# A change to a kernel

A Trainium2 kernel in raw Bass. Each change is traced through the code before it is run; then its result is given, and at the end why.

## The inputs

From the reference program:

~~~python
kernel_name = 'mk_macaron_d1_jaxref_r8_b28879'
_drawn_inputs = setup_inputs
def setup_inputs(seed: int=0):
    np.random.seed(seed)
    _w = jnp.asarray
    def _L0_attn_setup():
        import jax, jax.numpy as jnp
        import numpy as np
        D_MODEL = 256
        D_HEAD = 128
        N_HEADS = 16
        D_LATENT = 64
        B = 2
        S = 256
        key = jax.random.key(seed)
        ks = jax.random.split(key, 6)
        sc = 0.02
        return {'x': jax.random.normal(ks[0], (B, S, D_MODEL), jnp.float32), 'W_down': jax.random.normal(ks[1], (D_LATENT, D_MODEL), jnp.float32) * sc, 'W_uk': jax.random.normal(ks[2], (N_HEADS * D_HEAD, D_LATENT), jnp.float32) * sc, 'W_uv': jax.random.normal(ks[3], (N_HEADS * D_HEAD, D_LATENT), jnp.float32) * sc, 'W_q': jax.random.normal(ks[4], (N_HEADS * D_HEAD, D_MODEL), jnp.float32) * sc, 'W_o': jax.random.normal(ks[5], (D_MODEL, N_HEADS * D_HEAD), jnp.float32) * sc}
    _L0_attn_in = _L0_attn_setup()
    def _L0_ffn_setup():
        import jax, jax.numpy as jnp
        import numpy as np
        import math
        NUM_EXPERTS = 12
        TOP_K = 2
        CAP_FACTOR = 1.25
        key = jax.random.key(seed)
        k0, k1, k2, k3, k4 = jax.random.split(key, 5)
        B, S, H, F = (4, 512, 256, 32)
        hidden_states = jax.random.normal(k0, (B, S, H), jnp.float32)
        gate_w = jax.random.normal(k1, (NUM_EXPERTS, H), jnp.float32) * 0.02
        w1 = jax.random.normal(k2, (NUM_EXPERTS, F, H), jnp.float32) * 0.02
        w2 = jax.random.normal(k3, (NUM_EXPERTS, H, F), jnp.float32) * 0.02
        w3 = jax.random.normal(k4, (NUM_EXPERTS, F, H), jnp.float32) * 0.02
        return dict(hidden_states=hidden_states, gate_w=gate_w, w1=w1, w2=w2, w3=w3)
    _L0_ffn_in = _L0_ffn_setup()
    _d = {'L0_attn_x': _L0_attn_in['x'], 'L0_attn_W_down': _L0_attn_in['W_down'], 'L0_attn_W_uk': _L0_attn_in['W_uk'], 'L0_attn_W_uv': _L0_attn_in['W_uv'], 'L0_attn_W_q': _L0_attn_in['W_q'], 'L0_attn_W_o': _L0_attn_in['W_o'], 'L0_ffn_gate_w': _L0_ffn_in['gate_w'], 'L0_ffn_w1': _L0_ffn_in['w1'], 'L0_ffn_w2': _L0_ffn_in['w2'], 'L0_ffn_w3': _L0_ffn_in['w3']}
    _x0 = _d['L0_attn_x']
    _d['L0_attn_x'] = jax.random.normal(jax.random.fold_in(jax.random.key(seed), 1), (2, 512, 256), dtype=_x0.dtype)
    del _x0
    return _d
def setup_inputs(seed=0):
    import zlib
    import numpy as np
    out = dict(_drawn_inputs(seed))
    spreads = {}
    factors = {'L0_attn_W_down': 7.206,
     'L0_attn_W_uk': 8.0,
     'L0_attn_W_uv': 6.324,
     'L0_attn_W_q': 8.0,
     'L0_attn_W_o': 6.436,
     'L0_ffn_gate_w': 8.0,
     'L0_ffn_w1': 8.0,
     'L0_ffn_w2': 8.0,
     'L0_ffn_w3': 8.0}
    for name, (base, spread) in spreads.items():
        noise = np.random.default_rng([zlib.crc32(name.encode()), seed]).standard_normal(out[name].shape)
        drawn = base * np.exp(spread * noise) if base else spread * noise
        out[name] = jnp.asarray(drawn.astype(out[name].dtype))
    for name, factor in factors.items():
        out[name] = (out[name] * factor).astype(out[name].dtype)
    return out
~~~

## The kernel

This version passes the check below. Parts that the changes do not touch are left out, as marked.

~~~python
import concourse.bass as bass
from concourse import mybir
from contextlib import ExitStack
def bass_macaron_moe_mla_moe(
    nc: bass.Bass,
    x_in: bass.AP,
    W_down: bass.AP,
    W_uk: bass.AP,
    W_uv: bass.AP,
    W_q: bass.AP,
    W_o: bass.AP,
    gate_w: bass.AP,
    w1: bass.AP,
    w2: bass.AP,
    w3: bass.AP,
    out: bass.AP,
):
    F32 = mybir.dt.float32
    BF16 = mybir.dt.bfloat16
    FP16 = mybir.dt.float16
    I32 = mybir.dt.int32
    ALU = mybir.AluOpType
    ACT = mybir.ActivationFunctionType
    AX = mybir.AxisListType
    P = 128
    B, SEQ, D = x_in.shape
    T = B * SEQ
    NB = T // P
    SB = SEQ // P
    DC = D // P
    HALF = T // 2
    HB = HALF // P
    E, F, _ = w1.shape
    EF = E * F
    FC = EF // P
    EPC = P // F
    CAP = -(-T * 5 // (E * 4))
    LAT = W_down.shape[0]
    H = W_uk.shape[0] // P
    NP = H // 2
    SCALE = 1.0 / float(P) ** 0.5
    EPS = 1e-5
    HUGE = 1.5e38
    HEAD_UNITS = [[(0, 2, 0), (0, 0, 3 * P)], [(0, 3, 0)], [(0, 1, 0), (1, 1, 2 * P)],
                  [(1, 2, 0), (1, 0, 3 * P)], [(1, 3, 0)]]
    HU = len(HEAD_UNITS)
    UNITS = 2 * HU
    SEQ_DONE = {2: 0, 4: 1}
    SCORE_BANK = [0, 1, 2, 0, 1, 2, 0, 1, 2, 1]
    HELD_BY = [-4, -1, -2, 0, 1, 2, 3, 4, 5, 7]
    x_d = x_in.rearrange("b s d -> (b s) d").rearrange("(n p) d -> p n d", p=P)
    out_d = out.rearrange("b s d -> (b s) d").rearrange("(n p) d -> p n d", p=P)
    ctx = ExitStack()
    with ctx:
        def sb(name, shape, dt):
            return ctx.enter_context(nc.sbuf_tensor(name, shape, dt))
        def sem(name):
            return ctx.enter_context(nc.semaphore(name))
# ... lines 59 to 61 left out
        onesb = sb("onesb", [P, P], BF16)
# ... lines 63 to 66 left out
        X = sb("X", [P, NB, D], F32)
        xn = sb("xn", [P, NB, D], F32)
        xT = sb("xT", [P, DC, T], F32)
        xT_hi = sb("xT_hi", [P, DC, T], FP16)
# ... lines 71 to 99 left out
        w3n = sb("w3n", [P, FC, D], F32)
# ... lines 101 to 103 left out
        gateT = sb("gateT", [P, DC, E], F32)
# ... lines 105 to 127 left out
        nmax = sb("nmax", [P, UNITS, 2], F32)
        rsum = sb("rsum", [P, B, SB], F32)
        cst = sb("cst", [P, B, SB, LAT], F32)
        bank = [ctx.enter_context(nc.psum_tensor(f"bank{i}", [P, 512], F32)) for i in range(8)]
        ld = {n: sem(f"ld_{n}") for n in ("x0", "x1", "gate", "w1", "w3", "w2", "wd", "wq", "wuk", "wuv", "wo")}
        consts = sem("consts")
        const_step = sem("const_step")
        var_ready = [sem(f"var_ready{i}") for i in range(3)]
        std_ready = [sem(f"std_ready{i}") for i in range(3)]
        xn_ready = [sem(f"xn_ready{i}") for i in range(3)]
        xT_ps = [sem(f"xT_ps{i}") for i in range(3)]
        xT_32 = [sem(f"xT_32_{i}") for i in range(2)]
        xThi_ready = [sem(f"xThi_ready{i}") for i in range(3)]
        xTlo_ready = [sem(f"xTlo_ready{i}") for i in range(3)]
        lg_ps = [sem(f"lg_ps{i}") for i in range(2)]
# ... lines 143 to 150 left out
        z_ready = [sem(f"z_ready{i}") for i in range(2)]
# ... lines 152 to 156 left out
        hTlo_dve = [sem(f"hTlo_dve{i}") for i in range(2)]
        y_ps = [sem(f"y_ps{i}") for i in range(2)]
        x_added = [sem(f"x_added{i}") for i in range(3)]
        w_ps = sem("w_ps")
        w_hi = sem("w_hi")
        w_lo = sem("w_lo")
        m_ps = sem("m_ps")
        m_hi = sem("m_hi")
        m_lo = sem("m_lo")
        woT_ps = sem("woT_ps")
        woT_ready = sem("woT_ready")
        n_ps = sem("n_ps")
        n_hi = sem("n_hi")
# ... lines 170 to 197 left out
        def weight_splits():
            for n, wT in enumerate((w1T, w3T)):
                for c in range(DC):
                    yield bank[2 * n + c][:, 0:EF], [t[:, c, :] for t in wT]
            yield bank[4][:, 0:2 * D], [t[:, 0:2, :].rearrange("p j d -> p (j d)") for t in w2T]
            yield bank[5][:, 0:D], [t[:, 2, :] for t in w2T]
            src = bank[5][:, D:D + DC * LAT].rearrange("p (c l) -> p c l", c=DC)
            yield src.unsqueeze(2).to_broadcast([P, DC, 2, LAT]), [t[:, :, :, :] for t in wdT]
        N_W = 2 * DC + 3
        GATE_AT = D + DC * LAT
        def tokens(t):
            return slice(t * HALF, (t + 1) * HALF)
        def blk(n):
            return slice(n * P, (n + 1) * P)
        def beyond(i, j):
            return isinstance(i, int) and i * UNITS + j >= NP * UNITS
        @block.sync
        def _(sp):
            sp.dma_start(X[:, 0:HB, :], x_d[:, 0:HB, :]).then_inc(ld["x0"], 16)
            sp.dma_start(X[:, HB:NB, :], x_d[:, HB:NB, :]).then_inc(ld["x1"], 16)
            sp.dma_start(gaten[:, :], gate_w).then_inc(ld["gate"], 16)
            for c in range(DC):
                sp.dma_start(w2n[:, c, :].rearrange("p (e f) -> p e f", e=E),
                             w2[:, blk(c), :].rearrange("e p f -> p e f")).then_inc(ld["w2"], 16)
            sp.dma_start(wdn[:, :], W_down).then_inc(ld["wd"], 16)
            sp.dma_start(wq, W_q.rearrange("(h p) d -> p h d", p=P)).then_inc(ld["wq"], 16)
            sp.dma_start(wuk[:, :, :], W_uk.rearrange("(h p) l -> p h l", p=P)).then_inc(ld["wuk"], 16)
            sp.dma_start(wo, W_o.rearrange("(c p) n -> p c n", p=P)).then_inc(ld["wo"], 16)
            sp.dma_start(wuv[:, :, :], W_uv.rearrange("(h p) l -> p h l", p=P)).then_inc(ld["wuv"], 16)
            sp.wait_ge(woT_ready, 8)
            with sp.Fori(0, NP) as i:
                for t in range(2):
                    sp.wait_ge(u_lo, i * 2 + (t + 1))
                    for side in range(2):
                        for part in range(2):
                            sp.dma_start(uc[LAT * part:LAT * (part + 1), bass.ds(i * 2 + side, 1), tokens(t)],
                                         stage[LAT * side:LAT * (side + 1), 0, part:part + 1, tokens(t)]).then_inc(u_moved[t], 16)
            for n in range(NB):
                sp.wait_ge(x_added[2], n + 1)
                sp.dma_start(out_d[:, n, :], X[:, n, :]).then_inc(stored, 16)
            sp.wait_ge(stored, 16 * NB)
        @block.gpsimd
        def _(pool):
            nc.gpsimd.memset(ident[:, :], 0.0)
            nc.gpsimd.memset(tri[:, :], 1.0)
            nc.gpsimd.memset(onesb[:, :], 1.0)
            nc.gpsimd.memset(maskneg[:, :], 0.0)
            nc.gpsimd.memset(sel[:, :, :], 0.0)
            nc.gpsimd.memset(lat[:, :, LAT:LAT + 1], 1.0)
            nc.gpsimd.iota(rank_i[:, :, :], pattern=[[0, NB], [-1, E]], base=E, channel_multiplier=0).then_inc(const_step, 1)
            pool.wait_ge(const_step, 1)
            nc.gpsimd.affine_select(out=ident[:, :], in_=ident[:, :], compare_op=ALU.not_equal, fill=1.0,
                                    base=0, pattern=[[-1, P]], channel_multiplier=1)
            nc.gpsimd.affine_select(out=tri[:, :], in_=tri[:, :], compare_op=ALU.is_ge, fill=0.0,
                                    base=0, pattern=[[1, P]], channel_multiplier=-1)
            nc.gpsimd.affine_select(out=maskneg[:, :], in_=maskneg[:, :], compare_op=ALU.is_ge, fill=-1e30,
                                    base=0, pattern=[[-1, P]], channel_multiplier=1)
            nc.gpsimd.tensor_copy(rank[:, :, :], rank_i[:, :, :])
            nc.gpsimd.affine_select(out=sel[:, :, :], in_=sel[:, :, :], compare_op=ALU.not_equal, fill=1.0,
                                    base=0, pattern=[[EPC, FC], [1, EPC], [0, F]], channel_multiplier=-1).then_inc(const_step, 1)
            pool.wait_ge(const_step, 2)
            nc.gpsimd.tensor_copy(identb[:, :], ident[:, :])
            nc.gpsimd.affine_select(out=sel[:, :, :], in_=sel[:, :, :], compare_op=ALU.not_equal, fill=1.0,
                                    base=E, pattern=[[EPC, FC], [1, EPC], [0, F]], channel_multiplier=-1).then_inc(consts, 1)
            def ffn(L):
                k = 0
                for t in range(2):
                    for c in range(DC):
                        k += 1
                        pool.wait_ge(xThi_ready[2 * L], k)
                        nc.gpsimd.tensor_tensor(xT_lo[:, c, tokens(t)], xT[:, c, tokens(t)], xT_hi[:, c, tokens(t)],
                                                ALU.subtract).then_inc(xTlo_ready[2 * L], 1)
                for s in range(0, 2 * FC, 2):
                    t, j = divmod(s, FC)
                    pool.wait_ge(hThi_ready[L], s + 1)
                    nc.gpsimd.tensor_tensor(hT_lo[:, j, tokens(t)], g[:, j, tokens(t)], hT_hi[:, j, tokens(t)],
                                            ALU.subtract).then_inc(hTlo_pool[L], 1)
            ffn(0)
            pool.wait_ge(n_hi, 4)
            with pool.Fori(0, H - 1) as h:
                for b in range(B):
                    pool.wait_ge(ctx_free, h * B + (B + b + 1))
                    nc.gpsimd.tensor_copy(c_hi[:, SB * b:SB * (b + 1), bass.ts(h, LAT)], cst[:, b, :, :]).then_inc(chi_ready, 1)
                    pool.wait_ge(chi_ready, h * B + (b + 1))
                    nc.gpsimd.tensor_tensor(c_lo[:, SB * b:SB * (b + 1), bass.ts(h, LAT)], cst[:, b, :, :],
                                            c_hi[:, SB * b:SB * (b + 1), bass.ts(h, LAT)], ALU.subtract).then_inc(clo_ready, 1)
            ffn(1)
        @block.scalar
        def _(act):
            act.dma_start(w1n[:, :, :], w1.rearrange("e f d -> (e f) d").rearrange("(j p) d -> p j d", p=P)).then_inc(ld["w1"], 16)
            act.dma_start(w3n[:, :, :], w3.rearrange("e f d -> (e f) d").rearrange("(j p) d -> p j d", p=P)).then_inc(ld["w3"], 16)
            def layernorm_std(i, t):
                act.wait_ge(var_ready[i], t + 1)
                half = slice(t * HB, (t + 1) * HB)
                nc.scalar.activation(std[:, half], ve[:, half], ACT.Sqrt).then_inc(std_ready[i], 1)
            def split_xT(L, t):
                for c in range(DC):
                    act.wait_ge(xT_32[L], DC * t + c + 1)
                    nc.scalar.copy(xT_hi[:, c, tokens(t)], xT[:, c, tokens(t)]).then_inc(xThi_ready[2 * L], 1)
            def ffn(L):
                def copy_h1(s):
                    act.wait_ge(h_ps[L], s + 1)
                    if s >= 2:
                        act.wait_ge(z_ready[L], s - 1)
                    nc.scalar.copy(h1c[:, s % 2, :], bank[2 * (s % 2)][:, :]).then_inc(h1_ready[L], 1)
                def silu(s):
                    t, j = divmod(s, FC)
                    act.wait_ge(z_ready[L], s + 1)
                    nc.scalar.activation(g[:, j, tokens(t)], g[:, j, tokens(t)], ACT.Silu).then_inc(silu_ready[L], 1)
                def split_h(s):
                    t, j = divmod(s, FC)
                    act.wait_ge(hw_ready[L], s + 1)
                    nc.scalar.copy(hT_hi[:, j, tokens(t)], g[:, j, tokens(t)]).then_inc(hThi_ready[L], 1)
                copy_h1(0)
                copy_h1(1)
                split_xT(L, 1)
                silu(0)
                silu(1)
                act.wait_ge(dlt_ready[L], 1)
                nc.scalar.activation(e2[:, :], dlt[:, :], ACT.Exp).then_inc(e2_ready[L], 1)
                for s in range(2, 2 * FC - 1):
                    copy_h1(s)
                    if s > 2:
                        silu(s - 1)
                split_h(0)
                copy_h1(5)
                silu(4)
                split_h(1)
                silu(5)
                for s in range(2, 2 * FC):
                    split_h(s)
            layernorm_std(0, 0)
            for k, (src, dst) in enumerate(weight_splits()):
                act.wait_ge(w_ps, N_W if k >= N_W - 2 else k + 1)
                nc.scalar.copy(dst[0], src).then_inc(w_hi, 1)
                if k == 2 * DC - 1:
                    split_xT(0, 0)
                    layernorm_std(0, 1)
            ffn(0)
            for k in range(4):
                act.wait_ge(m_ps, k + 1)
                c, hg = divmod(k, 2)
                nc.scalar.activation(Mq[0][:, c, 8 * hg:8 * hg + 8, :].rearrange("p h l -> p (h l)"), bank[4 + k][:, :],
                                     ACT.Copy, scale=SCALE).then_inc(m_hi, 1)
            layernorm_std(1, 0)
            layernorm_std(1, 1)
            for k in range(8):
                act.wait_ge(woT_ps, k + 1)
                nc.scalar.copy(woT[:, 2 * k:2 * k + 2, :].rearrange("p h d -> p (h d)"), bank[k % 4][:, :]).then_inc(woT_ready, 1)
            for k in range(2 * DC):
                t, c = divmod(k, DC)
                act.wait_ge(xT_ps[1], k + 1)
                nc.scalar.copy(xT_hi[:, c, tokens(t)], bank[k][:, :]).then_inc(xThi_ready[1], 1)
            def split_queries(i, t):
                if not isinstance(i, int):
                    act.wait_ge(u_moved[t], i * 64)
                act.wait_ge(u_ps, i * 2 + (t + 1))
                nc.scalar.copy(stage[:, 0, 0, tokens(t)], bank[7][:, :]).then_inc(u_hi, 1)
            def exponent(i, j):
                u = j % UNITS
                act.wait_ge(max_ready, i * UNITS + (j + 1))
                for n, (b, q, at) in enumerate(HEAD_UNITS[u % HU]):
                    cols = slice(at, at + P * (q + 1))
                    last = nc.scalar.activation(prob[:, u % 2, cols], bank[SCORE_BANK[u]][:, cols], ACT.Exp,
                                                bias=nmax[:, u, n:n + 1])
                last.then_inc(prob_ready, 1)
            def split(i, j):
                act.wait_ge(pT_ps, i * UNITS + (j + 1))
                nc.scalar.copy(pT_hi[:, j % 2, :], bank[3 + j % 2][:, :]).then_inc(pThi_ready, 1)
            def attention_step(i, j, queries=True):
                if not beyond(i, j + 3):
                    exponent(i, j + 3)
                if queries and j in (1, 3):
                    split_queries(i + 1, j // 2)
                if not beyond(i, j + 2):
                    split(i, j + 2)
            split_queries(0, 0)
            for t in range(2):
                act.wait_ge(lat_ps, t + 1)
                nc.scalar.copy(latT_hi[:, tokens(t)], bank[4 + t][:, :]).then_inc(lat_hi, 1)
            act.wait_ge(lat_ps, 3)
            nc.scalar.copy(lat[:, :, 0:LAT], bank[6][:, :].rearrange("p (n l) -> p n l", n=NB)).then_inc(lat_hi, 1)
            split_queries(0, 1)
            for k in range(4):
                act.wait_ge(n_ps, k + 1)
                nc.scalar.copy(Nv[0][:, 2 * k:2 * k + 2, :].rearrange("p h d -> p (h d)"), bank[k][:, :]).then_inc(n_hi, 1)
            exponent(0, 0)
            exponent(0, 1)
# ... lines 386 to 392 left out
            for j in range(1, UNITS):
                attention_step(NP - 1, j, queries=False)
                if j in (UNITS - 2, UNITS - 1):
                    b = j - (UNITS - 2)
                    act.wait_ge(ctx_free, (H - 1) * B + B + b + 1)
                    nc.scalar.copy(c_hi[:, SB * b:SB * (b + 1), (H - 1) * LAT:H * LAT], cst[:, b, :, :]).then_inc(chi_last, 1)
            def context_hi(r, waited):
                act.wait_ge(cT_ps, waited)
                nc.scalar.copy(stage[:, r, 0, :], bank[2 * r][:, :].bitcast(BF16)).then_inc(cThi_ready, 1)
            context_hi(0, 1)
            with act.Fori(0, NB // 2 - 1) as i:
# ... lines 404 to 411 left out
        def _(dve):
            steps = [0]
            def link(ins):
                steps[0] += 1
                ins.then_inc(dve_step, 1)
                dve.wait_ge(dve_step, steps[0])
            def variances(i, t):
                half = range(HB * t, HB * (t + 1))
                if i == 0:
                    dve.wait_ge(ld[f"x{t}"], 16)
                for n in half:
                    last = nc.vector.bn_stats(st[:, n, :], X[:, n, :])
                link(last)
                for n in half:
                    last = nc.vector.bn_aggr(mv[:, n, :], st[:, n, :])
                link(last)
                nc.vector.tensor_scalar_add(ve[:, HB * t:HB * (t + 1)], mv[:, HB * t:HB * (t + 1), 1], EPS).then_inc(var_ready[i], 1)
            def normalise_tokens(i, t):
                dve.wait_ge(std_ready[i], t + 1)
                link(nc.vector.reciprocal(rstd[:, HB * t:HB * (t + 1)], std[:, HB * t:HB * (t + 1)]))
                for n in range(HB * t, HB * (t + 1)):
                    nc.vector.tensor_scalar(xn[:, n, :], X[:, n, :], mv[:, n, 0:1], rstd[:, n:n + 1],
                                            ALU.subtract, ALU.mult).then_inc(xn_ready[i], 1)
            def copy_xT(L, t):
                for c in range(DC):
                    dve.wait_ge(xT_ps[2 * L], DC * t + c + 1)
                    nc.vector.tensor_copy(xT[:, c, tokens(t)], bank[6 - 2 * t + c][:, :]).then_inc(xT_32[L], 1)
            def split_weights(ks):
                for k, (src, dst) in enumerate(weight_splits()):
                    if k in ks:
                        dve.wait_ge(w_hi, N_W if k >= N_W - 2 else k + 1)
                        nc.vector.tensor_tensor(dst[1], src, dst[0], ALU.subtract).then_inc(w_lo, 1)
            def over_experts(v):
                return v.unsqueeze(2).to_broadcast([P, NB, E])
            def choose(src, k):
                link(nc.vector.reduce_max(top[:, k, :], src, AX.X))
                link(nc.vector.tensor_tensor(eq[:, :, :], src, over_experts(top[:, k, :]), ALU.is_equal))
                link(nc.vector.tensor_tensor(tb[:, :, :], eq[:, :, :], rank[:, :, :], ALU.mult))
                link(nc.vector.reduce_max(tr[:, k, :], tb[:, :, :], AX.X))
                link(nc.vector.tensor_tensor(chosen[:, k, :, :], tb[:, :, :], over_experts(tr[:, k, :]), ALU.is_equal))
            def ffn(L):
                def product(s):
                    t, j = divmod(s, FC)
                    dve.wait_ge(h1_ready[L], s + 1)
                    nc.vector.tensor_tensor(g[:, j, tokens(t)], h1c[:, s % 2, :], bank[2 * (s % 2) + 1][:, :],
                                            ALU.mult).then_inc(z_ready[L], 1)
                def weigh(s):
                    t, j = divmod(s, FC)
                    dve.wait_ge(wexp_ps[L], s + 1)
                    dve.wait_ge(silu_ready[L], s + 1)
                    nc.vector.tensor_tensor(g[:, j, tokens(t)], g[:, j, tokens(t)], bank[5 + 2 * (s % 2)][:, :],
                                            ALU.mult).then_inc(hw_ready[L], 1)
                def split_h(s):
                    t, j = divmod(s, FC)
                    dve.wait_ge(hThi_ready[L], s + 1)
                    nc.vector.tensor_tensor(hT_lo[:, j, tokens(t)], g[:, j, tokens(t)], hT_hi[:, j, tokens(t)],
                                            ALU.subtract).then_inc(hTlo_dve[L], 1)
                product(0)
                product(1)
                dve.wait_ge(lg_ps[L], 1)
                link(nc.vector.tensor_copy(lg[:, :, :], bank[6][:, 0:NB * E].rearrange("p (n e) -> p n e", n=NB)))
                choose(lg[:, :, :], 0)
                link(nc.vector.tensor_scalar(cp[:, :, :], chosen[:, 0, :, :], -0.5, -2.0 * HUGE, ALU.add, ALU.mult))
                link(nc.vector.tensor_tensor(l2[:, :, :], lg[:, :, :], cp[:, :, :], ALU.min))
                choose(l2[:, :, :], 1)
                nc.vector.tensor_tensor(dlt[:, :], top[:, 1, :], top[:, 0, :], ALU.subtract).then_inc(dlt_ready[L], 1)
                dve.wait_ge(dlt_ready[L], 1)
                product(2)
                dve.wait_ge(e2_ready[L], 1)
                link(nc.vector.tensor_scalar_add(den[:, :], e2[:, :], 1.0))
                link(nc.vector.reciprocal(rec[:, :], den[:, :]))
                nc.vector.tensor_scalar(rw[:, 0, :], rec[:, :], 0.5, None, ALU.mult)
                link(nc.vector.scalar_tensor_tensor(out=rw[:, 1, :], in0=rec[:, :], scalar=0.5, in1=e2[:, :],
                                                    op0=ALU.mult, op1=ALU.mult))
# ... lines 486 to 491 left out
                    last = nc.vector.tensor_tensor(kept[:, k, :, :], kept[:, k, :, :], over_experts(rw[:, k, :]), ALU.mult)
                link(last)
                link(nc.vector.tensor_tensor(wgt[:, :, :], kept[:, 0, :, :], kept[:, 1, :, :], ALU.add))
                link(nc.vector.tensor_copy(wgt_hl[:, :, 0, :], wgt[:, :, :]))
                nc.vector.tensor_tensor(wgt_hl[:, :, 1, :], wgt[:, :, :], wgt_hl[:, :, 0, :],
                                        ALU.subtract).then_inc(wgt_ready[L], 1)
                product(3)
                dve.wait_ge(wgtT_ps[L], 1)
                nc.vector.tensor_copy(wgtT[:, :], bank[6][0:2 * E, :].bitcast(BF16)).then_inc(wgtT_ready[L], 1)
                product(4)
                weigh(0)
                weigh(1)
                product(5)
                weigh(2)
                split_h(1)
                weigh(3)
                weigh(4)
                split_h(3)
                weigh(5)
                split_h(5)
                for n in range(NB):
                    dve.wait_ge(y_ps[L], n + 1)
                    nc.vector.tensor_tensor(X[:, n, :], X[:, n, :], bank[n % 4][:, 0:D], ALU.add).then_inc(x_added[2 * L], 1)
                dve.wait_ge(x_added[2 * L], NB)
            variances(0, 0)
            normalise_tokens(0, 0)
            split_weights(range(2 * DC))
            copy_xT(0, 0)
            variances(0, 1)
            normalise_tokens(0, 1)
            split_weights(range(2 * DC, N_W))
            nc.vector.tensor_copy(gateT[:, :, :], bank[5][:, GATE_AT:GATE_AT + DC * E].rearrange("p (c e) -> p c e", c=DC)).then_inc(w_lo, 1)
            copy_xT(0, 1)
            dve.wait_ge(consts, 1)
            ffn(0)
            variances(1, 0)
            variances(1, 1)
            for k in range(4):
                dve.wait_ge(m_hi, k + 1)
# ... lines 531 to 536 left out
            for k in range(2 * DC):
                t, c = divmod(k, DC)
                dve.wait_ge(xThi_ready[1], k + 1)
                nc.vector.tensor_tensor(xT_lo[:, c, tokens(t)], bank[k][:, :], xT_hi[:, c, tokens(t)],
                                        ALU.subtract).then_inc(xTlo_ready[1], 1)
            def split_queries(i, t):
                dve.wait_ge(u_hi, i * 2 + (t + 1))
                nc.vector.tensor_tensor(stage[:, 0, 1, tokens(t)], bank[7][:, :], stage[:, 0, 0, tokens(t)],
                                        ALU.subtract).then_inc(u_lo, 1)
            def row_max(i, j):
                u = j % UNITS
                dve.wait_ge(s_ps, i * UNITS + (j + 1))
                parts = HEAD_UNITS[u % HU]
                src = bank[SCORE_BANK[u]]
                if len({q for _, q, _ in parts}) == 1:
                    last = nc.vector.tensor_reduce(nmax[:, u, 0:len(parts)], src[:, :].rearrange("p (a n) -> p a n", a=len(parts)),
                                                   AX.X, ALU.max, negate=True)
                else:
                    for n, (b, q, at) in enumerate(parts):
                        last = nc.vector.tensor_reduce(nmax[:, u, n:n + 1], src[:, at:at + P * (q + 1)], AX.X, ALU.max, negate=True)
                last.then_inc(max_ready, 1)
            def split(i, j):
                dve.wait_ge(pThi_ready, i * UNITS + (j + 1))
                nc.vector.tensor_tensor(pT_lo[:, j % 2, :], bank[3 + j % 2][:, :], pT_hi[:, j % 2, :],
                                        ALU.subtract).then_inc(pTlo_ready, 1)
            def normalise(i, side, b):
                src = bank[5 + b][:, 0:SB * (LAT + 1)].rearrange("p (q l) -> p q l", q=SB)
                dve.wait_ge(ctx_ps, i * (2 * B) + (side * B + b + 1))
                nc.vector.reciprocal(rsum[:, b, :], src[:, :, LAT]).then_inc(rsum_ready, 1)
                dve.wait_ge(clo_ready, i * (2 * B) + (side * B + 1 + b))
                dve.wait_ge(rsum_ready, i * (2 * B) + (side * B + b + 1))
                nc.vector.tensor_tensor(cst[:, b, :, :], src[:, :, 0:LAT],
                                        rsum[:, b, :].unsqueeze(2).to_broadcast([P, SB, LAT]), ALU.mult).then_inc(ctx_free, 1)
            def attention_step(i, j, queries=True):
                if not beyond(i, j + 1):
                    split(i, j + 1)
                if queries and j in (1, 3):
                    split_queries(i + 1, j // 2)
                if not beyond(i, j + 4):
                    row_max(i, j + 4)
                side, unit = divmod(j - 1, HU)
                if j and unit in SEQ_DONE:
                    normalise(i, side, SEQ_DONE[unit])
# ... lines 580 to 607 left out
            def context_lo(r, waited):
                dve.wait_ge(cThi_ready, waited)
                nc.vector.tensor_copy(stage[:, r, 1, :], bank[2 * r + 1][:, :].bitcast(BF16)).then_inc(cTlo_ready, 1)
            def add_attention(r, n, waited):
                dve.wait_ge(attn_ps, waited)
                nc.vector.tensor_tensor(X[:, bass.ds(n, 1), :], X[:, bass.ds(n, 1), :],
                                        bank[4 + r][:, 0:D].unsqueeze(1), ALU.add).then_inc(x_added[1], 1)
            context_lo(0, 1)
            with dve.Fori(0, NB // 2 - 1) as i:
# ... lines 617 to 619 left out
                add_attention(1, i * 2 + 1, i * 2 + 2)
            dve.wait_ge(x_added[1], NB - 2)
            variances(2, 0)
            context_lo(1, NB)
            add_attention(0, NB - 2, NB - 1)
            normalise_tokens(2, 0)
            copy_xT(1, 0)
            add_attention(1, NB - 1, NB)
            dve.wait_ge(x_added[1], NB)
            variances(2, 1)
            normalise_tokens(2, 1)
            copy_xT(1, 1)
            ffn(1)
        @block.tensor
        def _(pe):
            mm = nc.tensor.matmul
            def split_product(dst, left, right, K, start=True, stop=True):
                terms = [(0, 0, k) for k in range(K)] + [(0, 1, k) for k in range(K)] + [(1, 0, k) for k in range(K)]
                for n, (a, b, k) in enumerate(terms):
                    last = mm(dst, left(k)[a], right(k)[b], start=start and n == 0, stop=stop and n == len(terms) - 1)
                return last
            def transpose_xn(i, t, banks):
                pe.wait_ge(xn_ready[i], HB * (t + 1))
                for c in range(DC):
                    for n in range(HB):
                        last = nc.tensor.transpose(bank[banks + c][:, blk(n)], xn[:, HB * t + n, blk(c)], ident[:, :])
                    last.then_inc(xT_ps[i], 1)
            def ffn(L):
                def hidden(s, between=()):
                    t, j = divmod(s, FC)
                    done = 0
                    between = list(between)
                    pe.wait_ge(xThi_ready[2 * L], DC * (t + 1))
                    if s >= 2:
                        pe.wait_ge(z_ready[L], s - 1)
                    for part, wparts in ((0, (0, 1)), (1, (0,))):
                        if part:
                            pe.wait_ge(xTlo_ready[2 * L], DC * (t + 1))
                        for n, wT in enumerate((w1T, w3T)):
                            for w in wparts:
                                for k in range(DC):
                                    last = mm(bank[2 * (s % 2) + n][:, :], wT[w][:, k, blk(j)], (xT_hi, xT_lo)[part][:, k, tokens(t)],
                                              start=(part == 0 and w == 0 and k == 0), stop=(part == 1 and k == DC - 1))
                                    done += 1
                                    if between and between[0][0] == done:
                                        between.pop(0)[1]()
                    last.then_inc(h_ps[L], 1)
                def spread(s):
                    t, j = divmod(s, FC)
                    if s >= 2:
                        pe.wait_ge(hw_ready[L], s - 1)
                    mm(bank[5 + 2 * (s % 2)][:, :], sel[:, j, :], wgtT[:, tokens(t)], start=True, stop=True).then_inc(wexp_ps[L], 1)
                if L == 0:
                    pe.wait_ge(w_lo, 2 * DC)
                hidden(0)
                hidden(1)
                if L == 0:
                    pe.wait_ge(w_lo, N_W + 1)
                else:
                    pe.wait_ge(x_added[1], NB)
                transpose_xn(2 * L, 1, 4)
                for t in range(2):
                    pe.wait_ge(xT_32[L], DC * (t + 1))
                    for n in range(HB * t, HB * (t + 1)):
                        for c in range(DC):
                            last = mm(bank[6][:, n * E:(n + 1) * E], xT[:, c, blk(n)], gateT[:, c, :], start=(c == 0), stop=(c == DC - 1))
                last.then_inc(lg_ps[L], 1)
                def positions():
                    pe.wait_ge(dlt_ready[L], 1)
                    picks = chosen[:, :, :, :].rearrange("p s n e -> p (s n e)")
                    G = 2 * NB
                    mm(bank[5][:, 0:G * E], tri[:, :], picks, start=True, stop=False)
                    for k in range(1, G):
                        last = mm(bank[5][:, k * E:G * E], onesb[:, :], picks[:, 0:(G - k) * E], start=False, stop=(k == G - 1))
                    last.then_inc(pos_ps[L], 1)
                def transpose_weights():
                    pe.wait_ge(wgt_ready[L], 1)
                    for n in range(NB):
                        last = nc.tensor.transpose(bank[6][0:2 * E, :].bitcast(BF16)[:, blk(n)],
                                                   wgt_hl[:, n, :, :].rearrange("p a e -> p (a e)"), identb[:, :])
                    last.then_inc(wgtT_ps[L], 1)
                def first_spreads():
                    pe.wait_ge(wgtT_ready[L], 1)
                    spread(0)
                    spread(1)
                hidden(2)
                hidden(3, [(6, positions)])
                hidden(4, [(4, transpose_weights)])
                hidden(5, [(4, first_spreads)])
                for s in range(2, 2 * FC):
                    spread(s)
                pe.wait_ge(z_ready[L], 2 * FC)
                for n in range(NB):
                    t = n // HB
                    pe.wait_ge(hThi_ready[L], FC * (t + 1))
                    if n >= 4:
                        pe.wait_ge(x_added[2 * L], n - 3)
                    for part, wparts in ((0, (0, 1)), (1, (0,))):
                        if part:
                            pe.wait_ge(hTlo_pool[L], (2, 3)[t])
                            pe.wait_ge(hTlo_dve[L], (1, 3)[t])
                        for w in wparts:
                            for k in range(FC):
                                last = mm(bank[n % 4][:, 0:D], (hT_hi, hT_lo)[part][:, k, blk(n)], w2T[w][:, k, :],
                                          start=(part == 0 and w == 0 and k == 0), stop=(part == 1 and k == FC - 1))
                    last.then_inc(y_ps[L], 1)
            pe.wait_ge(consts, 1)
            for n, (wn, key) in enumerate(((w1n, "w1"), (w3n, "w3"))):
                pe.wait_ge(ld[key], 16)
                for c in range(DC):
                    for j in range(FC):
                        last = nc.tensor.transpose(bank[2 * n + c][:, blk(j)], wn[:, j, blk(c)], ident[:, :])
                    last.then_inc(w_ps, 1)
            transpose_xn(0, 0, 6)
            pe.wait_ge(ld["w2"], 16 * DC)
            for j in range(FC):
                for c in range(DC):
                    at = (j % 2) * D + c * P
                    last = nc.tensor.transpose(bank[4 + j // 2][:, at:at + P], w2n[:, c, blk(j)], ident[:, :])
                if j >= 1:
                    last.then_inc(w_ps, 1)
            pe.wait_ge(ld["gate"], 16)
            pe.wait_ge(ld["wd"], 16)
            for c in range(DC):
                nc.tensor.transpose(bank[5][:, GATE_AT + c * E:GATE_AT + (c + 1) * E], gaten[:, blk(c)], ident[0:E, 0:E])
# ... lines 745 to 747 left out
            ffn(0)
            pe.wait_ge(ld["wq"], 16)
            pe.wait_ge(ld["wuk"], 16)
            for k in range(4):
                c, hg = divmod(k, 2)
                for h in range(8):
                    last = mm(bank[4 + k][:, LAT * h:LAT * (h + 1)], wq[:, 8 * hg + h, blk(c)], wuk[:, 8 * hg + h, :], start=True, stop=True)
                last.then_inc(m_ps, 1)
            pe.wait_ge(x_added[0], NB)
            pe.wait_ge(ld["wo"], 16)
            for k in range(8):
                if k >= 4:
# ... lines 760 to 768 left out
            def queries(i, t):
                if not (isinstance(i, int) and t == 0):
                    pe.wait_ge(u_lo, i * 2 + t)
                split_product(bank[7][:, :],
                              lambda k: [m[:, k, bass.ds(i * 2, 2), :].rearrange("p h l -> p (h l)") for m in Mq],
                              lambda k: [xT_hi[:, k, tokens(t)], xT_lo[:, k, tokens(t)]], DC).then_inc(u_ps, 1)
# ... lines 775 to 791 left out
            def transposes(i, j):
                pe.wait_ge(prob_ready, i * UNITS + (j + 1))
                if not (isinstance(i, int) and i == 0 and j < 2):
                    pe.wait_ge(pTlo_ready, i * UNITS + (j - 1))
                for k in range(SB):
                    last = nc.tensor.transpose(bank[3 + j % 2][:, blk(k)], prob[:, j % 2, blk(k)], ident[:, :])
                last.then_inc(pT_ps, 1)
# ... lines 799 to 813 left out
            def attention_step(i, j, with_queries=True):
                if not beyond(i, j + 4):
                    scores(i, j + 4)
                if with_queries and j in (1, 3):
                    queries(i + 1, j // 2)
                context(i, j)
                if not beyond(i, j + 2):
                    transposes(i, j + 2)
# ... lines 822 to 856 left out
            def transpose_context(r, n):
                for part, src in enumerate((c_hi, c_lo)):
                    for k in range(NP):
                        last = nc.tensor.transpose(bank[2 * r + part][:, :].bitcast(BF16)[:, blk(k)], src[:, n, blk(k)], identb[:, :])
                last.then_inc(cT_ps, 1)
            def project(r, waited):
                pe.wait_ge(cTlo_ready, waited)
                split_product(bank[4 + r][:, 0:D],
                              lambda k: [stage[:, r, part, blk(k)] for part in range(2)],
                              lambda k: [m[:, k, :] for m in Nv], NP).then_inc(attn_ps, 1)
# ... lines 867 to 877 left out
_INS = ['L0_attn_x', 'L0_attn_W_down', 'L0_attn_W_uk', 'L0_attn_W_uv', 'L0_attn_W_q', 'L0_attn_W_o',
        'L0_ffn_gate_w', 'L0_ffn_w1', 'L0_ffn_w2', 'L0_ffn_w3']
_OUTS = [((2, 512, 256), 'float32')]
def kernel(**inputs):
# ... lines 882 to 887 left out
    for name in _INS:
        a = _np.ascontiguousarray(inputs[name])
        arrays[f"in_{name}_dram"] = a
        args.append(nc.dram_tensor(f"in_{name}_dram", a.shape, _mybir.dt.from_np(a.dtype), kind="ExternalInput").ap())
    for i, (shape, dtype) in enumerate(_OUTS):
        dt = _mybir.dt.from_np(_np.dtype(dtype))
        args.append(nc.dram_tensor(f"out_{i}_dram", shape, dt, kind="ExternalOutput").ap())
# ... lines 895 to 899 left out
~~~

## The check

Each version is built for the chip and then run in the instruction-level simulator with its race detector on. The run must end, and the outputs must be finite and agree with the reference within bounds. A version can fail by a data race, a semaphore race, a deadlock, NaN or inf, wrong values, a read of memory that it has not written, or a refusal by the build. The simulator fills memory that was never written with NaN and refuses most reads of bytes that still belong to an earlier tile. The race detector takes semaphore waits and drains, with what follows from them, as order. Queue order serves between TensorE's matmuls and transposes, except in the row-tile case below; on another engine it does not order a compute instruction's write after an earlier compute instruction's read, whatever the distance. It also counts as data races, when nothing orders them, two engines on one PSUM bank and 32-partition quadrant, reads included; two matmuls from different row tiles of one tiling mode into one bank and quadrant; and two Pool instructions in which different Q7 cores both read or both write the same 16 partitions, the cores being counted from each operand's start partition. A wait on an engine's compute instruction covers its earlier compute instructions. Most reads of SBUF or PSUM bytes last written under another tensor's name are refused, padding included.

## Change 1, to the kernel above

~~~diff
--- before.py
+++ after.py
@@ -131,6 +131,7 @@
         bank = [ctx.enter_context(nc.psum_tensor(f"bank{i}", [P, 512], F32)) for i in range(8)]
         ld = {n: sem(f"ld_{n}") for n in ("x0", "x1", "gate", "w1", "w3", "w2", "wd", "wq", "wuk", "wuv", "wo")}
         consts = sem("consts")
+        ones_ready = sem("ones_ready")
         const_step = sem("const_step")
         var_ready = [sem(f"var_ready{i}") for i in range(3)]
         std_ready = [sem(f"std_ready{i}") for i in range(3)]
@@ -160,6 +161,7 @@
         w_ps = sem("w_ps")
         w_hi = sem("w_hi")
         w_lo = sem("w_lo")
+        gateT_ready = sem("gateT_ready")
         m_ps = sem("m_ps")
         m_hi = sem("m_hi")
         m_lo = sem("m_lo")
@@ -213,8 +215,8 @@
             return isinstance(i, int) and i * UNITS + j >= NP * UNITS
         @block.sync
         def _(sp):
-            sp.dma_start(X[:, 0:HB, :], x_d[:, 0:HB, :]).then_inc(ld["x0"], 16)
-            sp.dma_start(X[:, HB:NB, :], x_d[:, HB:NB, :]).then_inc(ld["x1"], 16)
+            sp.dma_start(X[:, 0:HB // 2, :], x_d[:, 0:HB // 2, :]).then_inc(ld["x0"], 16)
+            sp.dma_start(w3n[:, :, :], w3.rearrange("e f d -> (e f) d").rearrange("(j p) d -> p j d", p=P)).then_inc(ld["w3"], 16)
             sp.dma_start(gaten[:, :], gate_w).then_inc(ld["gate"], 16)
             for c in range(DC):
                 sp.dma_start(w2n[:, c, :].rearrange("p (e f) -> p e f", e=E),
@@ -238,9 +240,9 @@
             sp.wait_ge(stored, 16 * NB)
         @block.gpsimd
         def _(pool):
+            nc.gpsimd.memset(onesb[:, :], 1.0).then_inc(ones_ready, 1)
             nc.gpsimd.memset(ident[:, :], 0.0)
             nc.gpsimd.memset(tri[:, :], 1.0)
-            nc.gpsimd.memset(onesb[:, :], 1.0)
             nc.gpsimd.memset(maskneg[:, :], 0.0)
             nc.gpsimd.memset(sel[:, :, :], 0.0)
             nc.gpsimd.memset(lat[:, :, LAT:LAT + 1], 1.0)
@@ -264,10 +266,10 @@
                 for t in range(2):
                     for c in range(DC):
                         k += 1
-                        pool.wait_ge(xThi_ready[2 * L], k)
+                        pool.wait_ge(xThi_ready[2 * L] if t else xT_32[L], k)
                         nc.gpsimd.tensor_tensor(xT_lo[:, c, tokens(t)], xT[:, c, tokens(t)], xT_hi[:, c, tokens(t)],
                                                 ALU.subtract).then_inc(xTlo_ready[2 * L], 1)
-                for s in range(0, 2 * FC, 2):
+                for s in (0, 1, 3):
                     t, j = divmod(s, FC)
                     pool.wait_ge(hThi_ready[L], s + 1)
                     nc.gpsimd.tensor_tensor(hT_lo[:, j, tokens(t)], g[:, j, tokens(t)], hT_hi[:, j, tokens(t)],
@@ -284,16 +286,20 @@
             ffn(1)
         @block.scalar
         def _(act):
+            act.dma_start(X[:, HB // 2:HB, :], x_d[:, HB // 2:HB, :]).then_inc(ld["x0"], 16)
             act.dma_start(w1n[:, :, :], w1.rearrange("e f d -> (e f) d").rearrange("(j p) d -> p j d", p=P)).then_inc(ld["w1"], 16)
-            act.dma_start(w3n[:, :, :], w3.rearrange("e f d -> (e f) d").rearrange("(j p) d -> p j d", p=P)).then_inc(ld["w3"], 16)
+            act.dma_start(X[:, HB:NB, :], x_d[:, HB:NB, :]).then_inc(ld["x1"], 16)
             def layernorm_std(i, t):
                 act.wait_ge(var_ready[i], t + 1)
                 half = slice(t * HB, (t + 1) * HB)
                 nc.scalar.activation(std[:, half], ve[:, half], ACT.Sqrt).then_inc(std_ready[i], 1)
             def split_xT(L, t):
                 for c in range(DC):
-                    act.wait_ge(xT_32[L], DC * t + c + 1)
-                    nc.scalar.copy(xT_hi[:, c, tokens(t)], xT[:, c, tokens(t)]).then_inc(xThi_ready[2 * L], 1)
+                    act.wait_ge(xT_32[L] if t else xT_ps[2 * L], DC * t + c + 1)
+                    nc.scalar.copy(xT_hi[:, c, tokens(t)], xT[:, c, tokens(t)] if t else bank[6 + c][:, :]).then_inc(xThi_ready[2 * L], 1)
+                if t == 0:
+                    for c in range(DC):
+                        nc.scalar.copy(xT[:, c, tokens(t)], bank[6 + c][:, :]).then_inc(xT_32[L], 1)
             def ffn(L):
                 def copy_h1(s):
                     act.wait_ge(h_ps[L], s + 1)
@@ -315,16 +321,18 @@
                 silu(1)
                 act.wait_ge(dlt_ready[L], 1)
                 nc.scalar.activation(e2[:, :], dlt[:, :], ACT.Exp).then_inc(e2_ready[L], 1)
-                for s in range(2, 2 * FC - 1):
-                    copy_h1(s)
-                    if s > 2:
-                        silu(s - 1)
+                copy_h1(2)
+                copy_h1(3)
+                silu(2)
+                silu(3)
                 split_h(0)
+                split_h(1)
+                copy_h1(4)
+                silu(4)
+                split_h(2)
                 copy_h1(5)
-                silu(4)
-                split_h(1)
                 silu(5)
-                for s in range(2, 2 * FC):
+                for s in range(3, 2 * FC):
                     split_h(s)
             layernorm_std(0, 0)
             for k, (src, dst) in enumerate(weight_splits()):
@@ -332,7 +340,8 @@
                 nc.scalar.copy(dst[0], src).then_inc(w_hi, 1)
                 if k == 2 * DC - 1:
                     split_xT(0, 0)
-                    layernorm_std(0, 1)
+            nc.scalar.copy(gateT[:, :, :], bank[5][:, GATE_AT:GATE_AT + DC * E].rearrange("p (c e) -> p c e", c=DC)).then_inc(gateT_ready, 1)
+            layernorm_std(0, 1)
             ffn(0)
             for k in range(4):
                 act.wait_ge(m_ps, k + 1)
@@ -418,7 +427,7 @@
             def variances(i, t):
                 half = range(HB * t, HB * (t + 1))
                 if i == 0:
-                    dve.wait_ge(ld[f"x{t}"], 16)
+                    dve.wait_ge(ld[f"x{t}"], 16 * (2 - t))
                 for n in half:
                     last = nc.vector.bn_stats(st[:, n, :], X[:, n, :])
                 link(last)
@@ -432,10 +441,10 @@
                 for n in range(HB * t, HB * (t + 1)):
                     nc.vector.tensor_scalar(xn[:, n, :], X[:, n, :], mv[:, n, 0:1], rstd[:, n:n + 1],
                                             ALU.subtract, ALU.mult).then_inc(xn_ready[i], 1)
-            def copy_xT(L, t):
+            def copy_xT(L):
                 for c in range(DC):
-                    dve.wait_ge(xT_ps[2 * L], DC * t + c + 1)
-                    nc.vector.tensor_copy(xT[:, c, tokens(t)], bank[6 - 2 * t + c][:, :]).then_inc(xT_32[L], 1)
+                    dve.wait_ge(xT_ps[2 * L], DC + c + 1)
+                    nc.vector.tensor_copy(xT[:, c, tokens(1)], bank[4 + c][:, :]).then_inc(xT_32[L], 1)
             def split_weights(ks):
                 for k, (src, dst) in enumerate(weight_splits()):
                     if k in ks:
@@ -476,7 +485,6 @@
                 choose(l2[:, :, :], 1)
                 nc.vector.tensor_tensor(dlt[:, :], top[:, 1, :], top[:, 0, :], ALU.subtract).then_inc(dlt_ready[L], 1)
                 dve.wait_ge(dlt_ready[L], 1)
-                product(2)
                 dve.wait_ge(e2_ready[L], 1)
                 link(nc.vector.tensor_scalar_add(den[:, :], e2[:, :], 1.0))
                 link(nc.vector.reciprocal(rec[:, :], den[:, :]))
@@ -495,19 +503,20 @@
                 link(nc.vector.tensor_copy(wgt_hl[:, :, 0, :], wgt[:, :, :]))
                 nc.vector.tensor_tensor(wgt_hl[:, :, 1, :], wgt[:, :, :], wgt_hl[:, :, 0, :],
                                         ALU.subtract).then_inc(wgt_ready[L], 1)
-                product(3)
+                product(2)
                 dve.wait_ge(wgtT_ps[L], 1)
                 nc.vector.tensor_copy(wgtT[:, :], bank[6][0:2 * E, :].bitcast(BF16)).then_inc(wgtT_ready[L], 1)
-                product(4)
+                product(3)
                 weigh(0)
                 weigh(1)
+                product(4)
+                weigh(2)
+                weigh(3)
+                split_h(2)
                 product(5)
-                weigh(2)
-                split_h(1)
-                weigh(3)
                 weigh(4)
-                split_h(3)
                 weigh(5)
+                split_h(4)
                 split_h(5)
                 for n in range(NB):
                     dve.wait_ge(y_ps[L], n + 1)
@@ -516,12 +525,10 @@
             variances(0, 0)
             normalise_tokens(0, 0)
             split_weights(range(2 * DC))
-            copy_xT(0, 0)
             variances(0, 1)
+            split_weights(range(2 * DC, N_W))
             normalise_tokens(0, 1)
-            split_weights(range(2 * DC, N_W))
-            nc.vector.tensor_copy(gateT[:, :, :], bank[5][:, GATE_AT:GATE_AT + DC * E].rearrange("p (c e) -> p c e", c=DC)).then_inc(w_lo, 1)
-            copy_xT(0, 1)
+            copy_xT(0)
             dve.wait_ge(consts, 1)
             ffn(0)
             variances(1, 0)
@@ -623,12 +630,11 @@
             context_lo(1, NB)
             add_attention(0, NB - 2, NB - 1)
             normalise_tokens(2, 0)
-            copy_xT(1, 0)
             add_attention(1, NB - 1, NB)
             dve.wait_ge(x_added[1], NB)
             variances(2, 1)
             normalise_tokens(2, 1)
-            copy_xT(1, 1)
+            copy_xT(1)
             ffn(1)
         @block.tensor
         def _(pe):
@@ -671,19 +677,24 @@
                     mm(bank[5 + 2 * (s % 2)][:, :], sel[:, j, :], wgtT[:, tokens(t)], start=True, stop=True).then_inc(wexp_ps[L], 1)
                 if L == 0:
                     pe.wait_ge(w_lo, 2 * DC)
+                def logits(n):
+                    if n % HB == 0:
+                        pe.wait_ge(xT_32[L], DC * (n // HB + 1))
+                    for c in range(DC):
+                        last = mm(bank[6][:, n * E:(n + 1) * E], xT[:, c, blk(n)], gateT[:, c, :], start=(c == 0), stop=(c == DC - 1))
+                    if n == NB - 1:
+                        last.then_inc(lg_ps[L], 1)
+                def second_half():
+                    if L == 0:
+                        pe.wait_ge(gateT_ready, 1)
+                        pe.wait_ge(w_lo, N_W)
+                    else:
+                        pe.wait_ge(x_added[1], NB)
+                    transpose_xn(2 * L, 1, 4)
                 hidden(0)
-                hidden(1)
-                if L == 0:
-                    pe.wait_ge(w_lo, N_W + 1)
-                else:
-                    pe.wait_ge(x_added[1], NB)
-                transpose_xn(2 * L, 1, 4)
-                for t in range(2):
-                    pe.wait_ge(xT_32[L], DC * (t + 1))
-                    for n in range(HB * t, HB * (t + 1)):
-                        for c in range(DC):
-                            last = mm(bank[6][:, n * E:(n + 1) * E], xT[:, c, blk(n)], gateT[:, c, :], start=(c == 0), stop=(c == DC - 1))
-                last.then_inc(lg_ps[L], 1)
+                hidden(1, [(8, second_half)] + [(8 + 1 + n, lambda n=n: logits(n)) for n in range(HB)])
+                for n in range(HB, NB):
+                    logits(n)
                 def positions():
                     pe.wait_ge(dlt_ready[L], 1)
                     picks = chosen[:, :, :, :].rearrange("p s n e -> p (s n e)")
@@ -698,19 +709,20 @@
                         last = nc.tensor.transpose(bank[6][0:2 * E, :].bitcast(BF16)[:, blk(n)],
                                                    wgt_hl[:, n, :, :].rearrange("p a e -> p (a e)"), identb[:, :])
                     last.then_inc(wgtT_ps[L], 1)
-                def first_spreads():
+                def spreads(*chunks):
                     pe.wait_ge(wgtT_ready[L], 1)
-                    spread(0)
-                    spread(1)
+                    for s in chunks:
+                        spread(s)
                 hidden(2)
-                hidden(3, [(6, positions)])
-                hidden(4, [(4, transpose_weights)])
-                hidden(5, [(4, first_spreads)])
-                for s in range(2, 2 * FC):
-                    spread(s)
-                pe.wait_ge(z_ready[L], 2 * FC)
+                hidden(3, [(6, positions), (12, transpose_weights)])
+                hidden(4, [(6, lambda: spreads(0, 1))])
+                hidden(5, [(4, lambda: spreads(2, 3))])
+                spread(4)
                 for n in range(NB):
                     t = n // HB
+                    if n == 2:
+                        spread(5)
+                        pe.wait_ge(z_ready[L], 2 * FC)
                     pe.wait_ge(hThi_ready[L], FC * (t + 1))
                     if n >= 4:
                         pe.wait_ge(x_added[2 * L], n - 3)
@@ -723,7 +735,10 @@
                                 last = mm(bank[n % 4][:, 0:D], (hT_hi, hT_lo)[part][:, k, blk(n)], w2T[w][:, k, :],
                                           start=(part == 0 and w == 0 and k == 0), stop=(part == 1 and k == FC - 1))
                     last.then_inc(y_ps[L], 1)
-            pe.wait_ge(consts, 1)
+            pe.wait_ge(ones_ready, 1)
+            for _ in range(12):
+                mm(bank[7][:, :], onesb[:, :], onesb[:, :].unsqueeze(1).to_broadcast([P, 512 // P, P]), start=True, stop=True)
+            pe.wait_ge(const_step, 2)
             for n, (wn, key) in enumerate(((w1n, "w1"), (w3n, "w3"))):
                 pe.wait_ge(ld[key], 16)
                 for c in range(DC):
~~~

### Trace

1. The hunks, with NB=8, HB=4, DC=2, FC=3, N_W=7, GATE_AT=384.
- New semaphores `ones_ready` and `gateT_ready`.
- SP: loads `X[:, 0:2]` on `ld["x0"]` and takes over the `w3n` load.
- Pool: `onesb` memset moves first and increments `ones_ready`.
- Pool `ffn`: t=0 waits on `xT_32`; `hT_lo` chunks become 0, 1, 3.
- ACT: loads `X[:, 2:4]` (`x0`) and `X[:, 4:8]` (`x1`); `split_xT(L, 0)` reads banks 6 and 7 into `xT_hi` and `xT`.
- ACT `ffn`: reordered.
- ACT: copies `gateT` from bank 5; `layernorm_std(0, 1)` follows it.
- DVE: the `x0` wait becomes 32; `copy_xT` covers half 1 only (banks 4, 5).
- DVE `ffn`: reordered, `hT_lo` chunks 2, 4, 5.
- DVE: drops the `gateT` copy and both half-0 copies; `split_weights(4..6)` precedes `normalise_tokens(0, 1)`.
- PE: `second_half` and `logits` go inside `hidden(1)`; spreads and the `z_ready` wait move.
- PE: 12 warm-up matmuls into bank 7; the `consts` wait becomes `const_step` 2.

2. Loads. Can `variances(0, 0)` start on half the data? Two DMAs add 16 each to `ld["x0"]`, and `16 * (2 - t)` is 32 for t=0, which needs both in full. For t=1 it is 16, with one DMA on `x1`.

3. Warm-up and constants. `onesb` is written under its own name before `pe.wait_ge(ones_ready, 1)`. The output is 512 fp32 columns, one bank. The next writer of bank 7 is `transpose_xn(0, 0, 6)`, on TensorE, where queue order serves. The moving operand has a step-0 middle dimension; on its legality the Trainium skill does not say, so it stays a small open risk of refusal.
The dropped `pe.wait_ge(consts, 1)` guarded `ident`, `tri`, `maskneg`, `identb` and `sel`. `const_step` 2 comes from a Pool instruction after the selects on the first three, and so covers them. `identb` and the last `sel` select reach PE through `dve.wait_ge(consts, 1)`, then `wgt_ready` and `wgtT_ready`.

4. Half 0 of `xT`. ACT waits `xT_ps[0]` 1 and 2, reads banks 6 and 7 into `xT_hi`, then reads them again into `xT`, bringing `xT_32` to 1 and 2. DVE meanwhile reads banks 0 to 3 only. Pool waits `xT_32` 1 and 2, which also covers the earlier `xT_hi` copies on ACT.
`xT_32` now has two incrementing engines. Can DVE's increments meet a wait for 1 or 2? DVE's copy needs `xT_ps` 3, from `second_half`, which follows `pe.wait_ge(xTlo_ready, 2)` in `hidden(0)`. That count needs Pool past `xT_32` 2, so ACT supplies 1 and 2 and DVE supplies 3 and 4. The ACT call `split_xT(1, 0)` and the PE transpose for L=1 are not among the printed lines.

5. Bank 5 in the weight phase. `weight_splits` yields k=5 from `bank[5][:, 0:D]` and k=6 from `bank[5][:, D:D + DC * LAT]`. ACT waits `w_ps` 7 for both, and the k=6 copy brings `w_hi` to 7. ACT's next instruction is the new `nc.scalar.copy(gateT[:, :, :], bank[5][:, GATE_AT:GATE_AT + DC * E]...)`, columns 384 to 407 on all 128 partitions, with no wait in front of it.
DVE runs `dve.wait_ge(w_hi, N_W if k >= N_W - 2 else k + 1)`, so it waits for 7 and then reads bank 5 for k=5 and k=6, also on 128 partitions. In the passing code that wait kept ACT out of bank 5 before DVE entered, and the `gateT` read was DVE's own.
Is ACT's copy ordered before DVE's reads? `w_hi` 7 covers ACT up to k=6, not the later copy. Only PE waits on `gateT_ready`. DVE's next wait on ACT is `std_ready` 2 in `normalise_tokens(0, 1)`, which now comes after `split_weights(range(2 * DC, N_W))`.
Are DVE's reads ordered before ACT's copy? ACT has no printed `w_lo` wait there. Its last wait that derives from DVE is `xT_ps` 2, which follows `normalise_tokens(0, 0)`, well before those reads.
The Trainium skill, page "PSUM — Partial Sum Buffer", states that ScalarE and VectorE on one bank and quadrant collide even when both read and the columns are disjoint. The check counts the same pairing. Both engines are released by the same k=6 copy, and the two reads are unordered on every schedule.

6. `second_half` and `logits`. A `hidden` call issues 8 + 4 = 12 matmuls, so hooks at 8, 9, 10, 11 and 12 all fire. For L=0 the overwrite of banks 4 and 5 waits `gateT_ready` 1 and `w_lo` 7, and DVE now makes 4 + 3 = 7 increments. For L=1 it waits `x_added[1]` 8. `logits(0)` waits `xT_32` 2 before writing bank 6, and `logits(4)` waits 4. Each logits group ends before the next `start` in bank 6, and the open groups of `hidden(1)` sit in banks 2 and 3.

7. Deadlock in `ffn`?
- `lg_ps` needs `xT_32` 4, which `copy_xT` gives before DVE's `ffn`.
- `hidden(2)` needs z 1 and `hidden(3)` needs z 2, from `product(0)` and `product(1)`.
- `h_ps` 4 sits on the twelfth matmul, issued before `transpose_weights` blocks on `wgt_ready`.
- `wgt_ready` needs `e2`, which precedes `copy_h1(2)` on ACT, and the positions, whose DVE side is left out.
- `product(2)` gives z 3 and opens `hidden(4)`, where `spreads(0, 1)` follows `wgtT_ready`.
- `weigh(0)` and `weigh(1)` free ACT's `split_h(0)` and `split_h(1)`; then come `copy_h1(4)` and `product(4)`.
- `hidden(5)` needs z 4 and its spreads need hw 1 and 2. `weigh(2)` lets ACT run `split_h(2)` and `copy_h1(5)`.
- `weigh(5)` needs `spread(5)` at n=2. Blocks n=0 and 1 need `hTlo_dve` 1, from `split_h(2)`, already passed.
Every wait is met in this order.

8. The later `z_ready` wait. Block n=0 writes bank 0, last read by `copy_h1(4)`; `hThi_ready` 3 is ACT's later `split_h(2)`. Block n=1 writes bank 1, last read by `product(4)`; `spread(4)` waited hw 3, which is `weigh(2)`, later on DVE. Banks 2 and 3 follow the wait for z 6. For t=0, Pool count 2 is chunks 0 and 1 and DVE count 1 is chunk 2. For t=1, count 3 on each gives chunk 3 and chunks 4 and 5.

9. Forecast. A refusal of the broadcast moving operand would come first but is only a possibility. The unordered ACT and DVE reads of bank 5 in step 5 are certain and occur before the first `ffn` gets under way. The other places close, so the version should fail with a PSUM bank data race.

Verdict before the run: it fails with a data race (chance of passing: 5 in 100).

### Result

The version failed with a data race.

~~~text
PsumBankConflict: PSUM bank conflict (core 0): DVE READ(bank5) and the earlier Activation READ(bank5) both use PSUM bank 5, partitions 0-31, and nothing orders them: the earlier instruction is Activation instruction #16 and engine DVE is only synchronized with Activation instructions through #15.
Prior Instruction I-274 : ACT TensorCopy out=[dt.float32@gateT_set:[[24, 128], [1, 24]]] in=[dt.float32@bank5_set+384:[[512, 128], [1, 24]]]  update:S[gateT_ready]++1
Current Instruction I-641 : DVE TensorTensor wait:S[w_hi]>=7 out=[dt.bfloat16@w2T_lo_set+512:[[768, 128], [1, 256]]] in=[dt.float32@bank5_set:[[512, 128], [1, 256]], dt.bfloat16@w2T_hi_set+512:[[768, 128], [1, 256]]] op=AluOpType.subtract  update:S[w_lo]++1
~~~

## Trying a fix

Step 5 found this fault. I-274 is ACT's unguarded `gateT` copy from bank 5; I-641 is DVE's k=5 split, released by `w_hi` 7, which reaches only Activation #15. ACT's copy is #16. It must wait for DVE's seventh `w_lo`, covering both bank 5 splits.

~~~diff
--- before.py
+++ after.py
@@ -341,4 +341,5 @@
                 if k == 2 * DC - 1:
                     split_xT(0, 0)
+            act.wait_ge(w_lo, N_W)
             nc.scalar.copy(gateT[:, :, :], bank[5][:, GATE_AT:GATE_AT + DC * E].rearrange("p (c e) -> p c e", c=DC)).then_inc(gateT_ready, 1)
             layernorm_std(0, 1)
~~~

`w_lo` reaches 4 + 3 = 7 only after DVE's last bank 5 read, so ACT's copy follows it. DVE needs only `w_hi` 7 for those splits, already supplied, and asks for `std_ready` 2 afterwards, so no cycle forms. The next bank 5 writer still waits for `gateT_ready`. The main risk is a second fault in the reordered `ffn` or the left-out lines; the printed counts close there. Chance of passing: 88 in 100.

The patched version passed the check.

The run confirms the added wait; the patched version was not run on a chip. It cures the fault and gives up the overlap of the `gateT` copy, and of `layernorm_std(0, 1)` behind it, with DVE's last splits. The forecast's "only after DVE's last bank 5 read" is false: `copy_xT(0)` reads bank 5 later, behind TensorE's `gateT_ready` wait. In `second_half`, `pe.wait_ge(w_lo, N_W)` is now implied by `gateT_ready`.

## Why change 1 failed

The deciding rule is in the Trainium skill, page "PSUM — Partial Sum Buffer": two engines that access one bank and quadrant at the same time collide, read against read included. Before the change, `w_hi` 7 marked ScalarE's last weight-phase read of bank 5, and the `gateT` read was DVE's own.

A chip would be harmed whenever the two reads overlap in time: that page reports status 1004 and wrong data for colliding readers (not run here).

The trace in hindsight. The trace's forecast was right, and step 5 decided it.

Step 5's "last wait that derives from DVE is `xT_ps` 2" is false: the later `w_ps` waits for 5 and 7 also follow `transpose_xn(0, 0, 6)`, though they reach the same DVE point, `xn_ready` 4.

Step 9's "before the first `ffn` gets under way" is false for TensorE: `hidden(0)` starts on `w_lo` 4 and `xThi_ready` 2, both reachable before the conflicting reads.

The doubt in step 3 is settled for the build, which accepted the step-0 operand. Steps 4 and 7 rested partly on left-out lines. The trace named no second fault, and the patched version showed none.

To carry over. When a PSUM read moves from VectorE to ScalarE or back, list every access by another engine to that bank and quadrant, reads and disjoint columns included. For each pair, check that one engine, before its access, waits directly or through a chain of waits on other engines for a semaphore count that the other raises with its access or a later compute instruction or drain, not with the instruction just before it.
